# A change to a kernel

A Trainium2 kernel in raw Bass. Each change is traced through the code before it is run; then its result is given, and at the end why.

## The inputs

The reference program's inputs, by name, type and shape:

~~~text
x: float32 [6250, 256]
src: int32 [200000]
dst: int32 [200000]
L0_gnn_w1: float32 [256, 256]
L0_gnn_b1: float32 [256]
L0_gnn_g1: float32 [256]
L0_gnn_bt1: float32 [256]
L0_gnn_wg: float32 [512, 512]
L0_gnn_bg: float32 [512]
L0_gnn_gg: float32 [512]
L0_gnn_btg: float32 [512]
L0_gnn_w2: float32 [256, 512]
L0_gnn_b2: float32 [256]
L0_gnn_g2: float32 [256]
L0_gnn_bt2: float32 [256]
L0_ffn_Wr: float32 [256, 8]
L0_ffn_br: float32 [8]
L0_ffn_W1: float32 [8, 256, 256]
L0_ffn_b1: float32 [8, 256]
L0_ffn_g1: float32 [8, 256]
L0_ffn_be1: float32 [8, 256]
L0_ffn_m1: float32 [8, 256]
L0_ffn_v1: float32 [8, 256]
L0_ffn_W2: float32 [8, 256, 256]
L0_ffn_b2: float32 [8, 256]
L0_ffn_g2: float32 [8, 256]
L0_ffn_be2: float32 [8, 256]
L0_ffn_m2: float32 [8, 256]
L0_ffn_v2: float32 [8, 256]
L0_ffn_Wo: float32 [8, 256, 256]
L0_ffn_bo: float32 [8, 256]
~~~

## The kernel

This version passes the check below. Parts that the changes do not touch are left out, as marked.

~~~python
from contextlib import ExitStack
import numpy as np
import concourse.bass as bass
from concourse import mybir
F32 = mybir.dt.float32
F32R = mybir.dt.float32r
BF16 = mybir.dt.bfloat16
I32 = mybir.dt.int32
ALU = mybir.AluOpType
ACT = mybir.ActivationFunctionType
AXX = mybir.AxisListType.X
P = 128
N = 6250
C = 256
KC = C // P
E = 200000
NE = 8
NT = -(-N // P)
TPC = 7
NCH = NT // TPC
CW = TPC * P
NP = NT * P
TAIL = N - (NT - 1) * P
CUT = 512
PIECES = ((0, CUT), (CUT, CW - CUT))
# ... lines 26 to 37 left out
EPS = 1e-5
# ... lines 39 to 48 left out
        at, out = self.base, {}
# ... lines 50 to 54 left out
    def at(self, name, shape, dtype, offset):
        return self.nc.alloc_sbuf_tensor_at(name, shape, dtype, offset=offset)
def build(nc, io):
    ctx = ExitStack()
    with ctx:
        plan = Plan(nc)
        def sem(name):
            return ctx.enter_context(nc.semaphore(name))
        gates = {}
        def wait(eng, s, value):
            eng.wait_ge(s, value)
            if not isinstance(value, int):
                eng.sem_inc(gates[eng.engine], 1)
        for e, nm in ((nc.tensor, "pe"), (nc.vector, "dve"), (nc.scalar, "act"), (nc.gpsimd, "pool"), (nc.sync, "sp")):
            gates[e.engine] = sem("gate_" + nm)
        ztab = nc.dram_tensor("ztab", (NP, C), F32, kind="Internal").ap()
        res_d = nc.dram_tensor("res_d", (NP, C), F32, kind="Internal").ap()
# ... lines 72 to 76 left out
        ident = plan.at("ident", [P, P], F32, common["ident"])
        vecs = plan.at("vecs", [P, 512], F32, common["vecs"])
# ... lines 79 to 82 left out
        def sub(base, *names_sizes):
            at, out = base, {}
            for name, size in names_sizes:
                out[name] = at
                at += -(-size // 64) * 64
                assert at <= plan.top, (name, at, plan.top)
            return out
        off = {}
# ... lines 91 to 95 left out
        def vec(name, j=None):
            a, k = off[name]
            return vecs[:, a:a + k] if j is None else vecs[:, a + j:a + j + 1]
# ... lines 99 to 106 left out
        def dv(name, j=None):
            a, k = der[name]
            return vecs[:, a:a + k] if j is None else vecs[:, a + j:a + j + 1]
# ... lines 110 to 112 left out
        ps = ctx.enter_context(nc.psum_tensor("ps", [P, 8, 512], F32))
        def banks(b, n):
            return ps[:, b:b + n, :].rearrange("p b n -> p (b n)")
        def newton(dve, var, eps, sd, rs, t):
            dve.reciprocal(rs, sd)
            dve.drain()
            dve.tensor_tensor(t, rs, rs, ALU.mult)
            dve.drain()
            dve.scalar_tensor_tensor(out=t, in0=var, scalar=eps, in1=t, op0=ALU.add, op1=ALU.mult)
            dve.drain()
            dve.tensor_scalar(t, t, -0.5, 1.5, ALU.mult, ALU.add)
            dve.drain()
            dve.tensor_tensor(rs, rs, t, ALU.mult)
            dve.drain()
        def three(pe, out, pairs, first, last):
            n = len(pairs)
            for i, ((wh, wl), (xh, xl)) in enumerate(pairs):
                pe.matmul(out, wh, xh, start=first and i == 0, stop=False)
                pe.matmul(out, wh, xl, start=False, stop=False)
                r = pe.matmul(out, wl, xh, start=False, stop=last and i == n - 1)
# ... lines 133 to 138 stand in the diff
            eng.dma_start(tile[112:P - 1, :], full[112:P - 1, :]).then_inc(s, 16)
            eng.dma_start(tile[P - 1:P, 0:LASTW], dram[(P - 1) * WIN:E].rearrange("(a w) -> a w", a=1)).then_inc(s, 16)
        def tile_of(arr, c, t):
            return arr[:, bass.ds(c * TPC + t, 1), :].rearrange("p a n -> p (a n)")
        def layer_stats(dve, arr, c, s_done):
            for t in range(TPC):
                dve.bn_stats(st1[:, t, :], tile_of(arr, c, t))
            dve.drain()
            for t in range(TPC):
                dve.bn_aggr(mv1[:, t, :], st1[:, t, :])
            dve.drain()
            dve.sem_inc(s_done, 1)
        def layer_apply(dve, out, arr, c):
            for t in range(TPC):
                r = dve.tensor_scalar(out[:, t, :], tile_of(arr, c, t), mv1[:, t, 0:1], rs1[:, t:t + 1], ALU.subtract, ALU.mult)
            return r
# ... lines 155 to 179 left out
        s_x, s_xt, s_vec, s_w1, s_dst = sem("s_x"), sem("s_xt"), sem("s_vec"), sem("s_w1"), sem("s_dst")
        s_zero, s_idn, s_wh, s_wl, s_sgn = sem("s_zero"), sem("s_idn"), sem("s_wh"), sem("s_wl"), sem("s_sgn")
        s_mv, s_sd, s_h0, s_T, s_hi, s_lo = sem("s_mv"), sem("s_sd"), sem("s_h0"), sem("s_T"), sem("s_hi"), sem("s_lo")
        s_Z, s_zc, s_TT, s_tab, s_zst, s_zcopy = sem("s_Z"), sem("s_zc"), sem("s_TT"), sem("s_tab"), sem("s_zst"), sem("s_zcopy")
        s_xr, s_tfree, s_store = sem("s_xr"), sem("s_tfree"), sem("s_store")
        s_bnd, s_src = sem("s_bnd"), sem("s_src")
        s_bnv, s_bsd = sem("s_bnv"), sem("s_bsd")
        mv1 = fine[:, 0:14].rearrange("p (t n) -> p t n", n=2)
        sd1, rs1, t1 = fine[:, 14:21], fine[:, 21:28], fine[:, 28:35]
        st1 = fine[:, 40:82].rearrange("p (t n) -> p t n", n=6)
        bmv = fine[:, 90:98].rearrange("p (t n) -> p t n", n=2)
        bsd, brs, bt = fine[:, 100:104], fine[:, 104:108], fine[:, 108:112]
        def bn_vectors(dve, blocks, gamma, beta, a, c, s_var, s_sqrt, nth):
# ... lines 193 to 195 left out
            dve.sem_inc(s_var, 1)
# ... lines 197 to 204 left out
        def bn_sqrt(act, blocks, s_var, s_sqrt, nth):
            act.wait_ge(s_var, nth)
            act.activation(bsd[:, 0:blocks], bmv[:, 0:blocks, 1], ACT.Sqrt, bias=dv("eps")).then_inc(s_sqrt, 1)
        def rows(dram, c, last):
            return dram[bass.ds(c * CW, CW), :].rearrange("(t p) n -> p t n", p=P)
        with nc.Block() as block:
            @block.sync
            def _(sp):
                sp.dma_start(vecs[:, 0:nvec], io["vecs"]).then_inc(s_vec, 16)
                sp.dma_start(w1r[:], io["w1T"]).then_inc(s_w1, 16)
                def load(c):
                    sp.dma_start(x_all[:, bass.ds(c * TPC, TPC), :], rows(io["x"], c, False)).then_inc(s_x, 16)
                def store(c, last):
                    wait(sp, s_xr, c + 1)
                    sp.dma_start(rows(res_d, c, last), x_all[:, bass.ds(c * TPC, TPC), :]).then_inc(s_store, 16)
                    wait(sp, s_tab, c + 2)
                    sp.dma_start(rows(ztab, c, last), tabc[:]).then_inc(s_store, 16)
                    if not last:
                        sp.dma_start(rows(runs, c, last), tabc[:]).then_inc(s_store, 16)
                    else:
# ... lines 225 to 227 left out
                        sp.dma_start(runs[N - TAIL:N, :], tabc[0:TAIL, TPC - 1, :]).then_inc(s_store, 16)
                    wait(sp, s_store, 48 * c + (64 if last else 48))
                    sp.sem_inc(s_tfree, 1)
# ... lines 231 to 241 left out
                sp.dma_start(x_all[:, (c + 2) * TPC:NT - 1, :],
                             io["x"][a:a + (TPC - 1) * P, :].rearrange("(t p) n -> p t n", p=P)).then_inc(s_x, 16)
                sp.dma_start(x_all[0:TAIL, NT - 1, :], io["x"][N - TAIL:N, :]).then_inc(s_xt, 16)
# ... lines 245 to 248 left out
            def _(pool):
# ... lines 250 to 256 left out
                def body(c, last):
                    xs = x_all[:, bass.ds(c * TPC, TPC), :]
                    wait(pool, s_h0, c + 1)
                    pool.tensor_tensor(xs, xs, h0c[:], ALU.add).then_inc(s_xr, 1)
# ... lines 261 to 263 left out
            def _(act):
                act.sem_inc(s_tab, 1)
                act.wait_ge(s_w1, 16)
                act.activation(w1h[:], w1r[:], ACT.Copy).then_inc(s_wh, 1)
                act.wait_ge(s_sgn, 1)
                def root(c):
                    wait(act, s_mv, c + 1)
                    act.activation(sd1, mv1[:, :, 1], ACT.Sqrt, bias=dv("eps")).then_inc(s_sd, 1)
                def hi(c):
                    wait(act, s_T, c + 1)
                    act.activation(h0h[:], psk(), ACT.Copy).then_inc(s_hi, 1)
                def z_out(c):
                    wait(act, s_zst, c + 1)
                    for m in range(KC):
                        wait(act, s_Z, 2 * c + m + 1)
                        act.activation(zc[:, m, :], banks(4 + 2 * m, 2)[:, 0:CW], ACT.Identity,
                                       bias=dv("sb1", m), scale=dv("sgn", m)).then_inc(s_zc, 1)
                def keep(c):
# ... lines 282 to 285 left out
                    act.activation(tabc[:].rearrange("p t n -> p (t n)"), banks(4, 4)[:, 0:TPC * C], ACT.Copy).then_inc(s_tab, 1)
# ... lines 287 to 300 left out
            def _(dve):
                dve.memset(x_all[96:P, NT - 1, :], 0.0).then_inc(s_zero, 1)
                dve.sem_inc(s_tfree, 1)
                dve.sem_inc(s_zst, 1)
# ... lines 305 to 314 left out
                dve.sem_inc(s_sgn, 1)
                dve.wait_ge(s_wh, 1)
                dve.tensor_tensor(w1l[:], w1r[:], w1h[:].bitcast(F32), ALU.subtract).then_inc(s_wl, 1)
                def norm(c, last=False):
                    wait(dve, s_x, 16 * c + 16)
                    if last:
                        dve.wait_ge(s_xt, 16)
                    layer_stats(dve, x_all, c, s_mv)
                    wait(dve, s_sd, c + 1)
                    newton(dve, mv1[:, :, 1], EPS, sd1, rs1, t1)
                    if not (isinstance(c, int) and c == 0):
                        wait(dve, s_xr, c)
                    layer_apply(dve, h0c, x_all, c).then_inc(s_h0, 1)
                def low(c):
                    wait(dve, s_hi, c + 1)
                    dve.tensor_tensor(h0l[:], psk(), h0h[:].bitcast(F32), ALU.subtract).then_inc(s_lo, 1)
# ... lines 331 to 350 left out
            def _(pe):
# ... lines 352 to 424 left out
        with nc.Block() as block:
            @block.gpsimd
            def _(pool):
# ... lines 428 to 449 left out
            def _(act):
# ... lines 451 to 475 left out
            def _(sp):
# ... lines 477 to 493 left out
            def _(dve):
# ... lines 495 to 558 left out
            def _(pe):
# ... lines 560 to 569 left out
                with pe.Fori(0, NHALF) as j:
                    wait(pe, s_hl, j + 1)
                    for m in range(GM):
                        wait(pe, s_aev, GM * j + m + 1)
                        cols = slice(m * P, (m + 1) * P)
# ... lines 575 to 578 left out
        with nc.Block() as block:
            @block.vector
            def _(dve):
# ... lines 582 to 648 left out
            def _(pe):
# ... lines 650 to 661 left out
            def _(pool):
                pool.wait_ge(s_c3, 1)
                pool.indirect_dma_start(fix[:], None, runs, bass.IndirectOffsetOnAxis(ap=fixi[:], axis=0)).then_inc(s_fg, 16)
                pool.wait_ge(s_p2d, 1)
                pool.indirect_dma_start(runs, bass.IndirectOffsetOnAxis(ap=fixi[:], axis=0), fix[:], None).then_inc(s_fx, 16)
# ... lines 667 to 675 left out
        s_wb, s_wbh, s_wbl, s_px = sem("s_wb"), sem("s_wbh"), sem("s_wbl"), sem("s_px")
        s_gm = [sem(f"s_gm{t}") for t in range(TPC)]
        s_T3, s_md, s_mh, s_ml, s_G, s_gev = (sem("s3_" + k) for k in "T md mh ml G gev".split())
# ... lines 679 to 685 left out
        with nc.Block() as block:
            @block.sync
            def _(sp):
                sp.dma_start(wbr[:], io["wgT"][:, KC:2 * KC, :]).then_inc(s_wb, 16)
                sp.wait_ge(s_wb, 16)
            @block.gpsimd
            def _(pool):
                def body(c, last):
                    wait(pool, s_px, c + 1)
                    for t in range(TPC):
                        pool.indirect_dma_start(gm[:, t, :], None, runs,
                                                bass.IndirectOffsetOnAxis(ap=pos_stage[:, t:t + 1], axis=0)).then_inc(s_gm[t], 16)
                chunks(pool, body)
            @block.scalar
            def _(act):
                act.activation(pos_stage[:], pos_i[:, 0:TPC], ACT.Copy).then_inc(s_px, 1)
                act.wait_ge(s_wb, 16)
                act.activation(wbh[:], wbr[:], ACT.Copy).then_inc(s_wbh, 1)
                def step(c, par, first, last):
                    wait(act, s_T3, c + 1)
                    if not last:
                        act.activation(pos_stage[:], pos_i[:, bass.ds(c * TPC + TPC, TPC)], ACT.Copy).then_inc(s_px, 1)
                    wait(act, s_md, c + 1)
                    act.activation(mh[:, par, :, :], psk(), ACT.Copy).then_inc(s_mh, 1)
# ... lines 710 to 712 left out
            def _(dve):
                dve.sem_inc(s_gev, 2)
                dve.wait_ge(s_wbh, 1)
                dve.tensor_tensor(wbl[:], wbr[:], wbh[:].bitcast(F32), ALU.subtract).then_inc(s_wbl, 1)
# ... lines 717 to 722 left out
                def low(c, par):
                    wait(dve, s_mh, c + 1)
                    dve.tensor_tensor(ml[:, par, :, :], psk(), mh[:, par, :, :].bitcast(F32), ALU.subtract).then_inc(s_ml, 1)
                def g_out(c, m):
                    wait(dve, s_G, GM * c + m + 1)
                    gs = gT[:, m, bass.ds(c * CW, CW)]
                    dve.tensor_tensor(gs, banks(4 + 2 * (m % 2), 2)[:, 0:CW], gs, ALU.add).then_inc(s_gev, 1)
# ... lines 730 to 733 left out
                def step(c, par, first, last):
                    g_out(c, 0)
                    g_out(c, 1)
                    if not last:
                        diff(c + 1)
                    g_out(c, 2)
                    if not last:
                        low(c + 1, 1 - par)
                    g_out(c, 3)
                    dve.drain()
                    for m in range(GM):
                        stats(c, m, last)
# ... lines 746 to 751 left out
            def _(pe):
# ... lines 753 to 758 left out
                def step(c, par, first, last):
                    wait(pe, s_ml, c + 1)
                    for m in range(GM):
                        wait(pe, s_gev, GM * c + m + 1)
                        cols = slice(m * P, (m + 1) * P)
                        for b, (a, w) in enumerate(PIECES):
                            r = three(pe, ps[:, 4 + 2 * (m % 2) + b, 0:w],
                                      [((wbh[:, k, cols], wbl[:, k, cols]), (mh[:, par, k, a:a + w], ml[:, par, k, a:a + w]))
                                       for k in range(KC)], True, True)
                        r.then_inc(s_G, 1)
                        if m == 1 and not last:
                            turn(c + 1)
# ... lines 771 to 776 left out
        oT = plan.at("oT", [P, KC, NP], F32, q["oT"])
# ... lines 778 to 783 left out
        s_w2, s_w2h, s_w2l, s_u, s_uh, s_ul, s_O, s_oev = (sem("s4_" + k) for k in "w2 w2h w2l u uh ul O oev".split())
        with nc.Block() as block:
            @block.sync
            def _(sp):
                sp.dma_start(w2r[:], io["w2T"]).then_inc(s_w2, 16)
                sp.wait_ge(s_w2, 16)
            @block.scalar
            def _(act):
                act.wait_ge(s_w2, 16)
                act.activation(w2h[:], w2r[:], ACT.Copy).then_inc(s_w2h, 1)
                def body(c, last):
                    for j in range(2):
                        wait(act, s_ul, 2 * c + j + 1)
                        for k in range(GM):
                            r = act.activation(u[:, j, k, :], gT[:, k, bass.ds(c * CW + j * HW, HW)], ACT.Gelu_apprx_tanh,
                                               bias=dv("cg", k), scale=dv("ag", k))
                        r.then_inc(s_u, 1)
                        act.drain()
                        wait(act, s_O, 2 * c + j + 1)
                        act.activation(uh[:, j, :, :], u[:, j, :, :], ACT.Copy).then_inc(s_uh, 1)
# ... lines 804 to 806 left out
            def _(dve):
                dve.sem_inc(s_ul, 2)
                dve.sem_inc(s_oev, 2)
                dve.wait_ge(s_w2h, 1)
                dve.tensor_tensor(w2l[:], w2r[:], w2h[:].bitcast(F32), ALU.subtract).then_inc(s_w2l, 1)
                dve.wait_ge(s_w2l, 1)
                def low(n, j):
                    wait(dve, s_uh, n + 1)
                    dve.tensor_tensor(ul[:, j, :, :], u[:, j, :, :], uh[:, j, :, :].bitcast(F32), ALU.subtract).then_inc(s_ul, 1)
# ... lines 816 to 818 left out
                        r = dve.tensor_scalar(oT[:, m, bass.ds(n * HW, HW)], ps[:, 2 * j + m, 0:HW], vec("b2", m), None, ALU.add)
# ... lines 820 to 837 left out
            def _(pe):
                pe.sem_inc(s_O, 2)
                pe.wait_ge(s_w2l, 1)
                def body(c, last):
                    for j in range(2):
                        wait(pe, s_ul, 2 * c + j + 3)
                        wait(pe, s_oev, 2 * c + j + 1)
                        for m in range(KC):
                            cols = slice(m * P, (m + 1) * P)
                            r = three(pe, ps[:, 2 * j + m, 0:HW],
                                      [((w2h[:, k, cols], w2l[:, k, cols]), (uh[:, j, k, :], ul[:, j, k, :]))
                                       for k in range(GM)], True, True)
                        r.then_inc(s_O, 1)
                chunks(pe, body)
        q = sub(free0, ("oT", MAT), ("hnl", MAT), ("y", NT * C * 4), ("wv", NT * NE * 4),
                ("wraw", 3 * KC * C * 4), ("wh", 3 * KC * C * 4), ("wl", 3 * KC * C * 4), ("bufs", 0))
# ... lines 854 to 919 stand in the diff
                for l, (sc, bi) in enumerate((("fs1", "fc1"), ("fs2", "fc2"))):
                    i = str(l + 1)
                    dve.tensor_tensor(dv(sc), dv("fve")[:, 16 * l:16 * l + 16], vec("fg" + i), ALU.mult)
                    dve.tensor_tensor(dv(bi), vec("fb" + i), vec("fm" + i), ALU.subtract)
                    dve.drain()
# ... lines 925 to 1008 stand in the diff
        h1h = plan.at("h1h", [P, KC, CW], F32R, b["h1h"])
        h1l = plan.at("h1l", [P, KC, CW], F32R, b["h1l"])
        h2h = plan.at("h2h", [P, KC, CW], F32R, b["h2h"])
        h2l = plan.at("h2l", [P, KC, CW], F32R, b["h2l"])
        s_mm, s_ev, s_hl_, s_acc, s_l3b, s_wsh, s_wsl, s_ld, s_out, s_outx = (
            sem("s6_" + k) for k in "mm ev hl acc l3b wsh wsl ld out outx".split())
        s_raw2 = sem("s_raw2")
        def expert_loop(eng, body):
            with eng.Fori(0, NE - 1) as e:
                with eng.Fori(0, NCH - 1) as c:
                    body(e, c, False, False)
                body(e, NCH - 1, True, False)
            with eng.Fori(0, NCH - 1) as c:
                body(NE - 1, c, False, True)
            body(NE - 1, NCH - 1, True, True)
        def count(e, c):
            return e * NCH + c
        with nc.Block() as block:
            @block.sync
            def _(sp):
                sp.dma_start(wraw[:].rearrange("p a k n -> p (a k n)"), io["Wx"][1]).then_inc(s_raw2, 16)
                with sp.Fori(1, NE - 1) as e:
                    wait(sp, s_wsl, 3 * e + 1)
                    sp.dma_start(wraw[:].rearrange("p a k n -> p (a k n)"),
                                 io["Wx"][bass.ds(e + 1, 1)].rearrange("a p n -> p (a n)")).then_inc(s_raw2, 16)
                n0 = (NE - 1) * NCH * TPC + TPC
                with sp.Fori(0, NCH - 1) as c:
                    wait(sp, s_acc, (c + 1) * TPC + n0)
                    sp.dma_start(rows(io["out"], c, False), y[:, bass.ds(c * TPC, TPC), :]).then_inc(s_out, 16)
                sp.wait_ge(s_acc, NCH * TPC + n0)
                a = (NCH - 1) * CW
                sp.dma_start(io["out"][a:a + (TPC - 1) * P, :].rearrange("(t p) n -> p t n", p=P),
                             y[:, NT - TPC:NT - 1, :]).then_inc(s_out, 16)
                sp.dma_start(io["out"][N - TAIL:N, :], y[0:TAIL, NT - 1, :]).then_inc(s_outx, 16)
# ... lines 1043 to 1047 left out
            def _(act):
                def evac(n, layer, e, m, hi):
# ... lines 1050 to 1052 left out
                    act.activation(av[:, m, :], block_banks(m), ACT.Relu, bias=bdv(bi, 2 * e + m), scale=bdv(sc, 2 * e + m)).then_inc(s_ev, 1)
                    act.drain()
                    act.activation(hi[:, m, :], av[:, m, :], ACT.Copy).then_inc(s_ev, 1)
                def split(e, j):
                    if j == 0:
                        wait(act, s_raw2, 16 * e + 16)
                    act.activation(fwh[:, j, :, :], wraw[:, j, :, :], ACT.Copy).then_inc(s_wsh, 1)
                def body(e, c, end, over):
                    n = count(e, c)
                    if end and not over:
                        split(e, 0)
                    for m in range(KC):
                        evac(2 * n + 1, 2, e, m, h2h)
                    if end and not over:
                        split(e, 1)
                    if not (end and over):
                        for m in range(KC):
                            evac(2 * n + 2, 1, e + 1 if end else e, m, h1h)
                    if end and not over:
                        wait(act, s_l3b, TPC * n + TPC)
                        split(e, 2)
# ... lines 1074 to 1077 left out
            def _(dve):
                dve.sem_inc(s_hl_, 2)
                dve.sem_inc(s_acc, TPC)
                dve.sem_inc(s_wsl, 1)
                def low(n, m, hi, lo):
                    wait(dve, s_ev, 4 * n + 2 * m + 2)
                    dve.tensor_tensor(lo[:, m, :], av[:, m, :], hi[:, m, :].bitcast(F32), ALU.subtract).then_inc(s_hl_, 1)
                def split(e, j):
                    wait(dve, s_wsh, 3 * e + j + 1)
                    dve.tensor_tensor(fwl[:, j, :, :], wraw[:, j, :, :], fwh[:, j, :, :].bitcast(F32), ALU.subtract).then_inc(s_wsl, 1)
                def body(e, c, end, over):
                    n = count(e, c)
                    if end and not over:
                        split(e, 0)
                    for m in range(KC):
                        low(2 * n + 1, m, h2h, h2l)
                    if end and not over:
                        split(e, 1)
                    if not (end and over):
                        low(2 * n + 2, 0, h1h, h1l)
                    for t in range(TPC):
                        if t == 2 and not (end and over):
# ... lines 1100 to 1106 stand in the diff
                        split(e, 2)
                for m in range(KC):
                    low(0, m, h1h, h1l)
                expert_loop(dve, body)
            @block.tensor
            def _(pe):
                def layer(j, src_h, src_l, at):
                    for m in range(KC):
                        cols = slice(m * P, (m + 1) * P)
                        for bk, (a, w) in enumerate(PIECES):
                            r = three(pe, ps[:, 2 * m + bk, 0:w],
                                      [((fwh[:, j, k, cols], fwl[:, j, k, cols]), (src_h(k, a, w), src_l(k, a, w)))
                                       for k in range(KC)], True, True)
                        r.then_inc(s_mm, 1)
                        yield
                def L1(n, c):
# ... lines 1123 to 1131 left out
                def body(e, c, end, over):
                    n = count(e, c)
                    wait(pe, s_wsl, 3 * e + 1 if not isinstance(e, int) else 3 * e + 1)
                    L2(2 * n + 1)
                    if not (end and over):
                        if end:
                            wait(pe, s_wsl, 3 * e + 2)
                        L1(2 * n + 2, 0 if end else c + 1)
                    wait(pe, s_hl_, 4 * n + 6)
                    for t in range(TPC):
                        wait(pe, s_acc, n * TPC + t + (5 if t < TPC - 4 else 4))
                        for k in range(KC):
                            st = slice(t * P, (t + 1) * P)
                            o = ps[:, 4 + t % 4, 0:C]
                            pe.matmul(o, h2h[:, k, st], fwh[:, 2, k, :], start=k == 0, stop=False)
                            pe.matmul(o, h2l[:, k, st], fwh[:, 2, k, :], start=False, stop=False)
                            last = pe.matmul(o, h2h[:, k, st], fwl[:, 2, k, :], start=False, stop=k == KC - 1)
# ... lines 1149 to 1155 stand in the diff
    from concourse.bass_utils import run_bass_kernel_spmd as run
    a = {k: np.ascontiguousarray(v) for k, v in inputs.items()}
    def cols(v):
        return np.ascontiguousarray(np.reshape(v, (-1, P)).T)
# ... lines 1160 to 1176 stand in the diff
    io = {k: nc.dram_tensor("in_" + k, v.shape, I32 if v.dtype.kind == "i" else F32, kind="ExternalInput").ap() for k, v in data.items()}
    io["out"] = nc.dram_tensor("out", (N, C), F32, kind="ExternalOutput").ap()
    build(nc, io)
    r = run(nc, [{"in_" + k: v for k, v in data.items()}], core_ids=[0])
    return r.results[0]["out"]
~~~

## The check

Each version is built for the chip and then run in the instruction-level simulator with its race detector on. The run must end, and the outputs must be finite and agree with the reference within bounds. A version can fail by a data race, a semaphore race, a deadlock, NaN or inf, wrong values, a read of memory that it has not written, or a refusal by the build. The simulator fills memory that was never written with NaN and refuses most reads of bytes that still belong to an earlier tile. The race detector takes semaphore waits and drains, with what follows from them, as order. Queue order serves between TensorE's matmuls and transposes, except in the row-tile case below; on another engine it does not order a compute instruction's write after an earlier compute instruction's read, whatever the distance. It also counts as data races, when nothing orders them, two engines on one PSUM bank and 32-partition quadrant, reads included; two matmuls from different row tiles of one tiling mode into one bank and quadrant; and two Pool instructions in which different Q7 cores both read or both write the same 16 partitions, the cores being counted from each operand's start partition. A wait on an engine's compute instruction covers its earlier compute instructions. Most reads of SBUF or PSUM bytes last written under another tensor's name are refused, padding included.

## Change 1, to the kernel above

~~~diff
--- before.py
+++ after.py
@@ -133,6 +133,8 @@
             return r
         def psk():
             return ps[:, 0:4, :].rearrange("p (k b) n -> p k (b n)", k=KC)[:, :, 0:CW]
+        def banks47():
+            return ps[:, 4:8, :].rearrange("p (k b) n -> p k (b n)", k=KC)[:, :, 0:CW]
         def windows(eng, tile, dram, s):
             full = dram[0:(P - 1) * WIN].rearrange("(p w) -> p w", w=WIN)
             eng.dma_start(tile[0:112, :], full[0:112, :]).then_inc(s, 16)
@@ -854,66 +856,124 @@
         hnh = plan.at("hnh", [P, KC, NP], F32R, q["oT"])
         hnl = plan.at("hnl", [P, KC, NP], F32R, q["hnl"])
         y = plan.at("y", [P, NT, C], F32, q["y"])
-        wv = plan.at("wv", [P, NT, NE], F32, q["wv"])
+        wv = plan.at("wv", [P, NT * NE], F32, q["wv"])
         wraw = plan.at("wraw", [P, 3, KC, C], F32, q["wraw"])
         fwh = plan.at("fwh", [P, 3, KC, C], F32R, q["wh"])
         fwl = plan.at("fwl", [P, 3, KC, C], F32R, q["wl"])
-        b = sub(q["bufs"], ("v", KC * CW * 4), ("hn", TPC * C * 4), ("wr", KC * P * 4), ("wrh", KC * P * 4), ("wrl", KC * P * 4),
-                ("lg", CW * 4), ("sm", 4 * TPC * NE * 4), ("wT", CW * 4), ("bo", C * 4))
+        b = sub(q["bufs"], ("v", KC * CW * 4), ("hn", TPC * C * 4), ("hnc", KC * CW * 4), ("wT", CW * 4),
+                ("wc", TPC * NE * 4), ("mx", 2 * NT * 4), ("bo", C * 4), ("wr", KC * NE * 4), ("brb", NE * 4), ("one", P * 4))
         v = plan.at("v", [P, KC, CW], F32, b["v"])
         hn = plan.at("hn", [P, TPC, C], F32, b["hn"])
-        wrr = plan.at("wrr", [P, KC, P], F32, b["wr"])
-        wrh = plan.at("wrh", [P, KC, P], F32R, b["wrh"])
-        wrl = plan.at("wrl", [P, KC, P], F32R, b["wrl"])
-        lg = plan.at("lg", [NE, CW], F32, b["lg"])
-        sm = plan.at("sm", [P, 4, TPC, NE], F32, b["sm"])
-        wT = plan.at("wT", [NE, CW], F32, b["wT"])
+        hnc = plan.at("hnc", [P, KC, CW], F32, b["hnc"])
+        wTc = plan.at("wTc", [NE, CW], F32, b["wT"])
+        wc = plan.at("wc", [P, TPC, NE], F32, b["wc"])
+        mx = plan.at("mx", [P, 2, NT], F32, b["mx"])
         bo = plan.at("bo", [NE, C], F32, b["bo"])
-        s_wr, s_wrh, s_wrl, s_res, s_v, s_V, s_x1, s_mv2, s_sd2, s_hn, s_N, s_nh, s_nl, s_L, s_lg, s_S, s_sub, s_exp, s_w, s_wT, s_wTs, s_B, s_y0, s_wr0 = (
-            sem("s5_" + k) for k in "wr wrh wrl res v V x1 mv2 sd2 hn N nh nl L lg S sub exp w wT wTs B y0 wr0".split())
-        s_raw, s_fh, s_fl, s_fsd, s_fv = sem("s_raw"), sem("s_fh"), sem("s_fl"), sem("s_fsd"), sem("s_fv")
+        wr = plan.at("wr", [P, KC, NE], F32, b["wr"])
+        br_row = plan.at("br_row", [1, NE], F32, b["brb"])
+        one_row = plan.at("one_row", [1, P], F32, b["one"])
+        s_wr, s_one, s_res, s_v, s_V, s_x1, s_mv2, s_sd2, s_hn, s_N, s_nh, s_nl, s_L, s_lg, s_sub, s_exp, s_w, s_wc, s_wT, s_wTs, s_B, s_y0 = (
+            sem("s5_" + k) for k in "wr one res v V x1 mv2 sd2 hn N nh nl L lg sub exp w wc wT wTs B y0".split())
+        s_raw, s_fh, s_fl, s_fsd, s_lgz = sem("s_raw"), sem("s_fh"), sem("s_fl"), sem("s_fsd"), sem("s_lgz")
+        LOGITS = slice(CUT - 2 * P, CUT - 2 * P + TPC * NE)
         with nc.Block() as block:
             @block.sync
             def _(sp):
-                sp.dma_start(y[:, 0:NT, :], res_d.rearrange("(t p) n -> p t n", p=P)).then_inc(s_res, 16)
+                sp.dma_start(wr[:], io["Wr"]).then_inc(s_wr, 16)
+                sp.dma_start(br_row[:], io["br"]).then_inc(s_wr, 16)
                 sp.dma_start(bo[:], io["bo"]).then_inc(s_wr, 16)
-                sp.wait_ge(s_wr0, 1)
-                sp.dma_start(wrr[:, :, 0:NE], io["Wr"]).then_inc(s_wr, 16)
+                def load(c):
+                    sp.dma_start(y[:, bass.ds(c * TPC, TPC), :], rows(res_d, c, False)).then_inc(s_res, 16)
+                load(0)
+                with sp.Fori(1, NCH) as c:
+                    wait(sp, s_res, 16 * c)
+                    load(c)
                 sp.dma_start(wraw[:].rearrange("p a k n -> p (a k n)"), io["Wx"][0]).then_inc(s_raw, 16)
                 sp.wait_ge(s_raw, 16)
             @block.scalar
             def _(act):
-                act.wait_ge(s_wr, 32)
-                act.activation(wrh[:], wrr[:], ACT.Copy).then_inc(s_wrh, 1)
+                def v_in(c):
+                    for k in range(KC):
+                        r = act.activation(v[:, k, :], oT[:, k, bass.ds(c * CW, CW)], ACT.Identity, bias=dv("c2", k), scale=dv("a2", k))
+                    r.then_inc(s_v, 1)
+                def root(c):
+                    wait(act, s_mv2, c + 1)
+                    act.activation(sd1, mv1[:, :, 1], ACT.Sqrt, bias=dv("eps")).then_inc(s_sd2, 1)
+                def parts(c):
+                    wait(act, s_N, c + 1)
+                    act.activation(hnh[:, :, bass.ds(c * CW, CW)], banks47(), ACT.Copy)
+                    act.activation(hnc[:], banks47(), ACT.Copy).then_inc(s_nh, 1)
+                def logits(c):
+                    wait(act, s_L, c + 1)
+                    act.activation(wv[:, bass.ds(c * TPC * NE, TPC * NE)], ps[:, 3, LOGITS], ACT.Copy).then_inc(s_lg, 1)
+                def step(c, more):
+                    parts(c)
+                    root(c + 1)
+                    logits(c)
+                    if more:
+                        wait(act, s_V, c + 2)
+                        v_in(c + 2)
+                v_in(0)
+                root(0)
+                wait(act, s_V, 1)
+                v_in(1)
+                with act.Fori(0, NCH - 2) as c:
+                    step(c, True)
+                step(NCH - 2, False)
+                parts(NCH - 1)
+                logits(NCH - 1)
+                act.wait_ge(s_sub, 1)
+                act.activation(wv[:], wv[:], ACT.Exp).then_inc(s_exp, 1)
+                act.activation(dv("fsd"), vecs[:, off["v1"][0]:off["v1"][0] + 32], ACT.Sqrt, bias=dv("epsb")).then_inc(s_fsd, 1)
                 act.wait_ge(s_raw, 16)
                 act.activation(fwh[:], wraw[:], ACT.Copy).then_inc(s_fh, 1)
-                act.wait_ge(s_fv, 1)
-                act.activation(dv("fsd"), vecs[:, off["v1"][0]:off["v1"][0] + 32], ACT.Sqrt, bias=dv("epsb")).then_inc(s_fsd, 1)
+                act.wait_ge(s_w, 1)
+                def wts(c):
+                    act.activation(wc[:].rearrange("p t n -> p (t n)"), wv[:, bass.ds(c * TPC * NE, TPC * NE)], ACT.Copy).then_inc(s_wc, 1)
+                wts(0)
                 def body(c, last):
-                    at = bass.ds(c * CW, CW)
-                    wait(act, s_V, c + 1)
-                    for k in range(KC):
-                        r = act.activation(v[:, k, :], oT[:, k, at], ACT.Identity, bias=dv("c2", k), scale=dv("a2", k))
-                    r.then_inc(s_v, 1)
-                    wait(act, s_mv2, c + 1)
-                    act.activation(sd1, mv1[:, :, 1], ACT.Sqrt, bias=dv("eps")).then_inc(s_sd2, 1)
-                    wait(act, s_N, c + 2)
-                    act.activation(hnh[:, :, at], psk(), ACT.Copy).then_inc(s_nh, 1)
-                    wait(act, s_L, c + 1)
-                    act.activation(lg[:], banks(4, 2)[0:NE, 0:CW], ACT.Identity, bias=vec("br", 0)[0:NE, :]).then_inc(s_lg, 1)
-                    wait(act, s_sub, c + 1)
-                    act.activation(sm[:, 1, :, :], sm[:, 0, :, :], ACT.Exp).then_inc(s_exp, 1)
                     wait(act, s_wT, c + 1)
-                    act.activation(wT[:], banks(4, 2)[0:NE, 0:CW], ACT.Copy).then_inc(s_wTs, 1)
+                    wait(act, s_B, c + 1)
+                    act.activation(wTc[:], banks(4, 2)[0:NE, 0:CW], ACT.Copy).then_inc(s_wTs, 1)
+                    if not last:
+                        wts(c + 1)
                 chunks(act, body)
             @block.vector
             def _(dve):
-                dve.memset(wrr[:], 0.0).then_inc(s_wr0, 1)
-                dve.sem_inc(s_fv, 1)
-                dve.wait_ge(s_wrh, 1)
-                dve.tensor_tensor(wrl[:], wrr[:], wrh[:].bitcast(F32), ALU.subtract).then_inc(s_wrl, 1)
-                dve.wait_ge(s_fh, 1)
-                dve.tensor_tensor(fwl[:], wraw[:], fwh[:].bitcast(F32), ALU.subtract).then_inc(s_fl, 1)
+                dve.memset(one_row[:], 1.0).then_inc(s_one, 1)
+                def x_one(c):
+                    ych = y[:, bass.ds(c * TPC, TPC), :].rearrange("p t n -> p (t n)")
+                    wait(dve, s_res, 16 * c + 16)
+                    wait(dve, s_V, c + 1)
+                    dve.tensor_tensor(ych, banks(0, 4)[:, 0:TPC * C], ych, ALU.add).then_inc(s_x1, 1)
+                    dve.drain()
+                    layer_stats(dve, y, c, s_mv2)
+                def norm(c):
+                    wait(dve, s_sd2, c + 1)
+                    newton(dve, mv1[:, :, 1], EPS, sd1, rs1, t1)
+                    layer_apply(dve, hn, y, c).then_inc(s_hn, 1)
+                def low(c):
+                    wait(dve, s_nh, c + 1)
+                    at = bass.ds(c * CW, CW)
+                    dve.tensor_tensor(hnl[:, :, at], banks47(), hnh[:, :, at].bitcast(F32), ALU.subtract).then_inc(s_nl, 1)
+                x_one(0)
+                norm(0)
+                with dve.Fori(0, NCH - 1) as c:
+                    x_one(c + 1)
+                    low(c)
+                    norm(c + 1)
+                low(NCH - 1)
+                w3 = wv[:].rearrange("p (t n) -> p t n", n=NE)
+                dve.wait_ge(s_lg, NCH)
+                dve.tensor_reduce(mx[:, 0, :], w3, AXX, ALU.max)
+                dve.drain()
+                dve.tensor_tensor(w3, w3, mx[:, 0, :].unsqueeze(2).to_broadcast([P, NT, NE]), ALU.subtract).then_inc(s_sub, 1)
+                dve.wait_ge(s_exp, 1)
+                dve.tensor_reduce(mx[:, 0, :], w3, AXX, ALU.add)
+                dve.drain()
+                dve.reciprocal(mx[:, 1, :], mx[:, 0, :])
+                dve.drain()
+                dve.tensor_tensor(w3, w3, mx[:, 1, :].unsqueeze(2).to_broadcast([P, NT, NE]), ALU.mult).then_inc(s_w, 1)
                 dve.wait_ge(s_fsd, 1)
                 a0 = off["v1"][0]
                 newton(dve, vecs[:, a0:a0 + 32], BN_EPS, dv("fsd"), dv("fve"), dv("ft"))
@@ -925,84 +985,64 @@
                     dve.tensor_tensor(dv(bi), dv(bi), dv(sc), ALU.mult)
                     dve.drain()
                     dve.tensor_tensor(dv(bi), dv(bi), vec("fbe" + i), ALU.add)
-                dve.wait_ge(s_res, 16)
-                dve.wait_ge(s_fl, 1)
+                dve.wait_ge(s_fh, 1)
+                dve.tensor_tensor(fwl[:], wraw[:], fwh[:].bitcast(F32), ALU.subtract).then_inc(s_fl, 1)
+                dve.sem_inc(s_y0, 1)
                 def body(c, last):
                     ych = y[:, bass.ds(c * TPC, TPC), :].rearrange("p t n -> p (t n)")
-                    wait(dve, s_V, c + 2)
-                    dve.tensor_tensor(ych, banks(0, 4)[:, 0:TPC * C], ych, ALU.add).then_inc(s_x1, 1)
-                    dve.drain()
-                    for t in range(TPC):
-                        dve.bn_stats(st1[:, t, :], y[:, bass.ds(c * TPC + t, 1), :].rearrange("p a n -> p (a n)"))
-                    dve.drain()
-                    for t in range(TPC):
-                        dve.bn_aggr(mv1[:, t, :], st1[:, t, :])
-                    dve.drain()
-                    dve.sem_inc(s_mv2, 1)
-                    wait(dve, s_sd2, c + 1)
-                    newton(dve, mv1[:, :, 1], EPS, sd1, rs1, t1)
-                    wait(dve, s_N, c + 1)
-                    for t in range(TPC):
-                        r = dve.tensor_scalar(hn[:, t, :], y[:, bass.ds(c * TPC + t, 1), :].rearrange("p a n -> p (a n)"),
-                                              mv1[:, t, 0:1], rs1[:, t:t + 1], ALU.subtract, ALU.mult)
-                    r.then_inc(s_hn, 1)
-                    wait(dve, s_nh, c + 1)
-                    at = bass.ds(c * CW, CW)
-                    dve.tensor_tensor(hnl[:, :, at], psk(), hnh[:, :, at].bitcast(F32), ALU.subtract).then_inc(s_nl, 1)
-                    wait(dve, s_S, c + 1)
-                    lt = ps[:, 6, 0:TPC * NE].rearrange("p (t n) -> p t n", n=NE)
-                    mx = sm[:, 3, :, 0:1]
-                    dve.tensor_reduce(mx.rearrange("p t a -> p (t a)"), lt, AXX, ALU.max)
-                    dve.drain()
-                    dve.tensor_tensor(sm[:, 0, :, :], lt, mx.to_broadcast([P, TPC, NE]), ALU.subtract).then_inc(s_sub, 1)
-                    wait(dve, s_exp, c + 1)
-                    dve.tensor_reduce(mx.rearrange("p t a -> p (t a)"), sm[:, 1, :, :], AXX, ALU.add)
-                    dve.drain()
-                    dve.reciprocal(sm[:, 3, :, 1:2], mx)
-                    dve.drain()
-                    dve.tensor_tensor(sm[:, 2, :, :], sm[:, 1, :, :], sm[:, 3, :, 1:2].to_broadcast([P, TPC, NE]), ALU.mult)
-                    dve.drain()
-                    dve.sem_inc(s_w, 1)
-                    dve.tensor_copy(wv[:, bass.ds(c * TPC, TPC), :], sm[:, 2, :, :])
-                    wait(dve, s_B, c + 1)
+                    wait(dve, s_B, c + 2)
                     dve.tensor_tensor(ych, banks(0, 4)[:, 0:TPC * C], ych, ALU.add).then_inc(s_y0, 1)
-                dve.sem_inc(s_y0, 1)
                 chunks(dve, body)
             @block.tensor
             def _(pe):
-                pe.sem_inc(s_V, 1)
-                pe.sem_inc(s_N, 1)
-                pe.wait_ge(s_wrl, 1)
-                def body(c, last):
+                pe.wait_ge(s_one, 1)
+                pe.wait_ge(s_wr, 48)
+                def turn_v(c):
                     wait(pe, s_v, c + 1)
-                    wait(pe, s_y0, c + 1)
                     for t in range(TPC):
                         for k in range(KC):
                             r = pe.transpose(banks(0, 4)[:, t * C + k * P:t * C + (k + 1) * P], v[:, k, t * P:(t + 1) * P], ident[:])
                     r.then_inc(s_V, 1)
+                def turn_n(c):
                     wait(pe, s_hn, c + 1)
                     for t in range(TPC):
                         for k in range(KC):
-                            r = pe.transpose(banks(2 * k, 2)[:, t * P:(t + 1) * P], hn[:, t, k * P:(k + 1) * P], ident[:])
+                            r = pe.transpose(banks(4 + 2 * k, 2)[:, t * P:(t + 1) * P], hn[:, t, k * P:(k + 1) * P], ident[:])
                     r.then_inc(s_N, 1)
+                def logits(c):
+                    wait(pe, s_nh, c + 1)
+                    for t in range(TPC):
+                        out = ps[:, 3, LOGITS.start + t * NE:LOGITS.start + (t + 1) * NE]
+                        pe.matmul(out, one_row[:], br_row[:], start=True, stop=False)
+                        for k in range(KC):
+                            r = pe.matmul(out, hnc[:, k, t * P:(t + 1) * P], wr[:, k, :], start=False, stop=k == KC - 1)
+                    r.then_inc(s_L, 1)
+                turn_v(0)
+                with pe.Fori(0, NCH - 1) as c:
+                    wait(pe, s_x1, c + 1)
+                    turn_v(c + 1)
+                    turn_n(c)
+                    logits(c)
                     wait(pe, s_nl, c + 1)
-                    for bk, (a, w) in enumerate(PIECES):
-                        r = three(pe, ps[:, 4 + bk, 0:w],
-                                  [((wrh[:, k, :], wrl[:, k, :]),
-                                    (hnh[:, k, bass.ds(c * CW + a, w)], hnl[:, k, bass.ds(c * CW + a, w)])) for k in range(KC)], True, True)
-                    r.then_inc(s_L, 1)
                     wait(pe, s_lg, c + 1)
+                turn_n(NCH - 1)
+                logits(NCH - 1)
+                pe.wait_ge(s_nl, NCH)
+                def turn_w(c):
+                    wait(pe, s_wc, c + 1)
                     for t in range(TPC):
-                        r = pe.transpose(ps[:, 6, t * NE:(t + 1) * NE], lg[:, t * P:(t + 1) * P], ident[0:NE, 0:NE])
-                    r.then_inc(s_S, 1)
-                    wait(pe, s_w, c + 1)
+                        r = pe.transpose(banks(4, 2)[0:NE, t * P:(t + 1) * P], wc[:, t, :], ident[:])
+                    r.then_inc(s_wT, 1)
+                turn_w(0)
+                pe.sem_inc(s_B, 1)
+                def body(c, last):
+                    wait(pe, s_wTs, c + 1)
+                    wait(pe, s_y0, c + 1)
                     for t in range(TPC):
-                        r = pe.transpose(banks(4, 2)[0:NE, t * P:(t + 1) * P], sm[:, 2, t, :], ident[:])
-                    r.then_inc(s_wT, 1)
-                    wait(pe, s_wTs, c + 1)
-                    for t in range(TPC):
-                        r = pe.matmul(banks(0, 4)[:, t * C:(t + 1) * C], wT[:, t * P:(t + 1) * P], bo[:], start=True, stop=True)
+                        r = pe.matmul(banks(0, 4)[:, t * C:(t + 1) * C], wTc[:, t * P:(t + 1) * P], bo[:], start=True, stop=True)
                     r.then_inc(s_B, 1)
+                    if not last:
+                        turn_w(c + 1)
                 chunks(pe, body)
         b = sub(q["bufs"], ("a", 2 * CW * 4), ("h1h", KC * CW * 4), ("h1l", KC * CW * 4), ("h2h", KC * CW * 4), ("h2l", KC * CW * 4))
         av = plan.at("av", [P, 2, CW], F32, b["a"])
@@ -1100,7 +1140,7 @@
                             low(2 * n + 2, 1, h1h, h1l)
                         wait(dve, s_l3b, n * TPC + t + 1)
                         yt = y[:, bass.ds(c * TPC + t, 1), :].rearrange("p a n -> p (a n)")
-                        wt = wv[:].rearrange("p t n -> p (t n)")[:, bass.ds((c * TPC + t) * NE + e, 1)]
+                        wt = wv[:, bass.ds((c * TPC + t) * NE + e, 1)]
                         dve.scalar_tensor_tensor(out=yt, in0=ps[:, 4 + t % 4, 0:C], scalar=wt, in1=yt,
                                                  op0=ALU.mult, op1=ALU.add).then_inc(s_acc, 1)
                     if end and not over:
@@ -1149,7 +1189,7 @@
                         last.then_inc(s_l3b, 1)
                 L1(0, 0)
                 expert_loop(pe, body)
-VECS = [("b1", 2), ("g1", 2), ("bt1", 2), ("bg", 4), ("gg", 4), ("btg", 4), ("b2", 2), ("g2", 2), ("bt2", 2), ("br", 1),
+VECS = [("b1", 2), ("g1", 2), ("bt1", 2), ("bg", 4), ("gg", 4), ("btg", 4), ("b2", 2), ("g2", 2), ("bt2", 2),
         ("fb1", 16), ("fg1", 16), ("fbe1", 16), ("fm1", 16), ("v1", 16), ("v2", 16), ("fb2", 16), ("fg2", 16), ("fbe2", 16), ("fm2", 16)]
 def kernel(**inputs):
     from concourse import bacc
@@ -1160,17 +1200,15 @@
     def blocks(w):
         return np.ascontiguousarray(w.reshape(w.shape[0] // P, P, w.shape[1]).transpose(1, 0, 2))
     g, f = "L0_gnn_", "L0_ffn_"
-    br = np.zeros((P, 1), np.float32)
-    br[0:NE, 0] = a[f + "br"]
     named = {"b1": a[g + "b1"], "g1": a[g + "g1"], "bt1": a[g + "bt1"], "bg": a[g + "bg"], "gg": a[g + "gg"], "btg": a[g + "btg"],
              "b2": a[g + "b2"], "g2": a[g + "g2"], "bt2": a[g + "bt2"],
              "fb1": a[f + "b1"], "fg1": a[f + "g1"], "fbe1": a[f + "be1"], "fm1": a[f + "m1"], "v1": a[f + "v1"],
              "fb2": a[f + "b2"], "fg2": a[f + "g2"], "fbe2": a[f + "be2"], "fm2": a[f + "m2"], "v2": a[f + "v2"]}
     data = {
         "x": a["x"], "src": a["src"], "dst": a["dst"],
-        "vecs": np.concatenate([br if n == "br" else cols(named[n]) for n, _ in VECS], axis=1),
+        "vecs": np.concatenate([cols(named[n]) for n, _ in VECS], axis=1),
         "w1T": blocks(a[g + "w1"].T), "wgT": blocks(a[g + "wg"].T), "w2T": blocks(a[g + "w2"].T),
-        "Wr": blocks(a[f + "Wr"]), "bo": a[f + "bo"],
+        "Wr": blocks(a[f + "Wr"]), "br": a[f + "br"].reshape(1, NE), "bo": a[f + "bo"],
         "Wx": np.stack([np.concatenate([blocks(a[f + k][e]).reshape(P, KC * C) for k in ("W1", "W2", "Wo")], axis=1) for e in range(NE)]),
     }
     nc = bacc.Bacc("TRN2", target_bir_lowering=False, num_devices=1)
~~~

### Trace

1. Hunks in order.
- H1 adds `banks47()`: banks 4-7 as [P,2,896], k=0 in banks 4-5, k=1 in banks 6-7.
- H2 makes `wv` [P,392] and adds `hnc`, `wTc`, `wc`, `mx`, `wr`, `br_row`, `one_row`. `LOGITS` = 256:312. `y` loads per chunk on `s_res`; `s_wr` has three DMAs. The ACT program and the first DVE half become a pipeline.
- H3 adds the DVE tail (`s_fl`, `s_y0`, `s_B`) and the PE program: `turn_v` to banks 0-3, `turn_n` to banks 4-7, `logits` to bank 3, `turn_w` to banks 4-5.
- H4 indexes `wt` into the flat `wv`.
- H5 and H6 take `br` out of `vecs` and make it a [1,8] input.

2. Constants and space. NT=49, NCH=7, CW=896, TPC*C=1792. The new `bufs`, rounded to 64 bytes, are 7168×3 + 3584 + 256 + 448 + 1024 + 64 + 64 + 512 = 27456. The next block places 5×7168 = 35840 from the same `q["bufs"]`, so 27456 stays under `plan.top`. Semaphores in this block drop from 29 to 27.

3. DMAs. PE waits `s_wr` 48, the full count of `wr`, `br_row` and `bo`. `load(c)` issues only after `wait(sp, s_res, 16 * c)`, so one load is in flight at a time. DVE's `16 * c + 16` (16, 32, up to 112) can be met only by load c landing. `one_row` is covered by `s_one`.

4. Operands. The bias matmul has lhsT [1,128], rhs [1,8] and out [128,8]. The next two have lhsT [128,128] and rhs [128,8], all fp32 in SBUF and starting at partition 0. No two of them lie in different row tiles of one mode. Each t opens with `start=True` after group t-1 has closed. The Trainium skill, "PSUM — Partial Sum Buffer", states that this clears written-bits and not data, so finished logits and transposed `v` columns survive.

5. Progress. PE trip c needs `s_x1` c+1, then `s_v` c+2. ACT gives that in `step(c-1)` (the prologue for c=0) after `s_L` c and `s_V` c+1, both issued earlier by PE. `root(c+1)` needs `s_mv2` c+2, from `x_one(c+1)`, which needs `s_V` c+2, issued before `turn_n(c)`. `low(c)` needs `s_nh` c+1 from `parts(c)`. The totals are seven each for `v_in`, `root`, `parts` and `logits`, so `s_lg` reaches 7. No cycle appears.

6. Contents of bank 3. `banks(0, 4)[:, 0:TPC * C]` spans 1792 columns: banks 0-2 whole and bank 3 columns 0:256. `LOGITS` is columns 256:312 of bank 3, on all 128 partitions. The bytes are disjoint, but bank and quadrants are shared. The same page states that disjoint columns of one bank and quadrant still collide between two engines. Bank 3 has four users: PE `turn_v`, the DVE add in `x_one`, PE `logits` and ACT `logits`.

7. Is PE `logits(c)` ordered against the DVE add in `x_one(c+1)`? Trip c=0:
- PE runs `wait s_x1 1`, `turn_v(1)` (`s_v` 2, gives `s_V`=2), `turn_n(0)` (`s_hn` 1), then `logits(0)` behind `wait(pe, s_nh, c + 1)` only.
- DVE runs `norm(0)`, then `x_one(1)`, which waits `s_res` 32 and `s_V` 2 and issues `dve.tensor_tensor(ych, banks(0, 4)[:, 0:TPC * C], ych, ALU.add)`.
- Read before write: `s_x1` 1 and `s_hn` 1 come from `x_one(0)` and `norm(0)`, both earlier on DVE than this add. `s_nh` 1 comes from `parts(0)`, and before it ACT has waited on `s_mv2` 1, `s_V` 1 and `s_N` 1. `root(1)`, which waits `s_mv2` 2, stands after `parts(0)` in `step`. PE waits `s_x1` 2 only at the top of trip 1. So nothing puts the add first.
- Write before read: DVE never waits on `s_L`, and `s_V` 2 fires before `logits(0)` starts. So nothing puts the matmuls first.
- The `gates` increments in `wait` have no printed waiter.
Trip 3 has the same shape: `logits(3)` knows `s_x1` 4 while `x_one(4)` produces 5. Trip 5 pairs `logits(5)` with `x_one(6)`. The epilogue `logits(6)` follows `s_hn` 7 and is clear. A PE write and a DVE read of bank 3 are therefore unordered on trips 0 to 5.

8. The other bank 3 pairs. ACT `logits(c)` follows `root(c+1)`, whose `s_mv2` c+2 comes after the add and its drain, so the two reads are apart. `turn_v(c+2)` follows `wait(pe, s_lg, c + 1)` and `s_x1` c+2. The `bo` matmuls follow `s_wTs` 1, which lies downstream of `s_lg` 7 through `s_w`.

9. Banks 4-7 and SBUF reuse.
- `turn_n(c+1)` follows `s_nl` c+1, which follows `s_nh` c+1. DVE `low` reads after both ACT copies, since the wait on the second covers the first.
- `hn`: `norm(c+1)` follows `low(c)`, hence `s_N` c+1. This replaces the removed `s_N` wait.
- `v`: it is guarded by `wait(act, s_V, c + 2)`.
- `hnc`: `parts(c+1)` follows ACT's wait on `s_L` c+1.
- `hnh` over `oT`: chunk c is written after `s_N` c+1, downstream of `s_v` c+1. The layouts match, so later `oT` chunks keep their name.
- `mv1`, `rs1`, `sd1`: the drain after the add separates `layer_apply(c)` from the new statistics, and `s_mv2` orders `root`.

10. Softmax and tail. `mx` row 0 is rewritten after `s_exp`, which follows `s_sub`; the other steps drain. `wts(c+1)` follows `s_wT` c+1. `wTc` waits `s_B` c+1: the value 1 is the seed and c+1 marks matmul group c-1. DVE waits c+2, which is group c. `turn_w(0)` follows `s_nl` 7, and `turn_w(c+1)` follows `s_wTs` c+1. `s_y0` c+1 guards banks 0-3. The H4 index peaks at 48×8+7 = 391, inside 392. The removed `s_fl` wait leaves `fwl` to the block boundary, whose handling is not printed; it lies later than step 7 in any case. `chunks` and the `off` table are also left out.

11. Weighing. No refusal by the build, deadlock or unwritten read shows in the printed lines. The pair in step 7 lacks an ordering on every schedule and arises on the first pipeline trip, ahead of anything in the tail. The forecast is a data race: a PSUM bank 3 conflict between the PE `logits(0)` matmuls and the DVE add in `x_one(1)`.

Verdict before the run: it fails with a data race (chance of passing: 4 in 100).

### Result

The version failed with a data race.

~~~text
PsumBankConflict: PSUM bank conflict (core 0): PE WRITE(ps) and the earlier DVE READ(ps) both use PSUM bank 3, partitions 0-31, and nothing orders them: the earlier instruction is DVE instruction #2454 and engine PE is only synchronized with DVE instructions through #2453.
Prior Instruction I-3774 : DVE TensorTensor out=[dt.float32@y_3560_set:R[DVE_tmp_3781][[12544, 128], [1, 1792]]] in=[dt.float32@ps_set:[[4096, 128], [1, 1792]], dt.float32@y_3560_set:R[DVE_tmp_3781][[12544, 128], [1, 1792]]] op=AluOpType.add  update:S[s5_x1]++1
Current Instruction I-4005 :  PE Matmult out=[dt.float32@ps_set+1792:[[4096, 128], [1, 8]]] in=[dt.float32@br_row_3573_set:[[8, 1], [1, 8]], dt.float32@one_row_3574_set:[[128, 1], [1, 128]]] start_tensor_calc=True stop_tensor_calc=False tile_size=(32, 128) tile_position=(0, 0) 
~~~

## Trying a fix

Step 7 of the trace found it: DVE #2454, the `s5_x1` add, reads `[1, 1792]`, which reaches bank 3; the PE write at `ps_set+1792` is column 256 there, the bias matmul of `logits(c)`. A repair must put `s_x1` c+2 before `logits(c)`; waiting after `turn_n(c)` leaves both transposes free.

~~~diff
--- before.py
+++ after.py
@@ -1023,4 +1023,5 @@
                     turn_v(c + 1)
                     turn_n(c)
+                    wait(pe, s_x1, c + 2)
                     logits(c)
                     wait(pe, s_nl, c + 1)
~~~

The add in `x_one(c+1)` needs only its load, `s_V` c+2 and `norm(c)`, none of which needs `logits(c)`, so the wait can be met. Seven increments cover the last trip's count of 7. The next `s_x1` increment needs `s_V` c+3, issued after this wait, so no semaphore race follows. The remaining risk is a later fault in the rewritten softmax and tail, hidden by this early stop; the recount found none. Chance of passing: 84 in 100.

The patched version passed the check.

The pass confirms that the added wait removes the conflict and that the rewritten softmax and tail hold in the simulator; the patched version was not run on a chip. It cures the fault, since the bank 3 matmuls now start after the add has read. It gives up the overlap of `logits(c)` with the add of `x_one(c+1)`. The sentence before the run that a repair must put `s_x1` c+2 before `logits(c)` is too strict: a DVE wait on `s_L` c+1 before that add would order the pair the other way, though it was not run. The epilogue's `logits(NCH - 1)` needs no such wait, because `s_hn` 7 covers it.

## Why change 1 failed

Two engines on one bank and 32-partition quadrant need an order, even at disjoint columns; the Trainium skill, "PSUM — Partial Sum Buffer", states this. Before the change, the logits went to banks 4-5, and PE reached them only after `s_nl` of the same chunk, with no later chunk's add in flight. By that page, a chip run in which the two overlap raises the collision error and the reader mostly gets wrong data.

The trace in hindsight. Step 7 decided it: it listed PE's waits before `logits(0)`, found none covering the add in `x_one(1)`, and named the pair in the message.

Step 6 is false in "Bank 3 has four users": there are six, since the `bo` matmuls and the tail DVE add also use `banks(0, 4)` up to column 1792. Step 8 treated those matmuls anyway.

Step 10 left `fwl` to the unprinted block boundary, and `chunks` and `off` to left-out lines. The patched version differs from the failing one by one wait only, so the pass bears out that these parts, the fit in space of step 2 and the progress argument of step 5 hold in the simulator.

To carry over. When a change places a matmul output in the spare columns of a PSUM bank that another engine reads or writes, list every user of that bank and quadrant. In a pipelined loop, check that each pair of users on different engines is ordered one way or the other, also where one of them already works on the next chunk.
